# A change to a kernel

A Trainium2 kernel in Tile for eight cores. Each change is traced through the code before it is run; then its result is given, and at the end why.

## The inputs

From the reference program:

~~~python
kernel_name = 'mk_audio_tower_d1_tok_audfeat512_r4_b3d935'
~~~

The reference program's inputs, by name, type and shape, before any split over the cores:

~~~text
x: bfloat16 [64, 125, 64]
L0_tok_W: bfloat16 [128, 320]
L0_tok_b: bfloat16 [128]
L0_tok_gamma: bfloat16 [128]
L0_tok_beta: bfloat16 [128]
L0_attn_Wq: bfloat16 [128, 128]
L0_attn_bq: bfloat16 [128]
L0_attn_Wk: bfloat16 [128, 128]
L0_attn_bk: bfloat16 [128]
L0_attn_Wv: bfloat16 [128, 128]
L0_attn_bv: bfloat16 [128]
L0_attn_Wo: bfloat16 [128, 128]
L0_attn_bo: bfloat16 [128]
L0_ffn_Wr: bfloat16 [128, 4]
L0_ffn_br: bfloat16 [4]
L0_ffn_Wgate: bfloat16 [4, 128, 4]
L0_ffn_bgate: bfloat16 [4, 4]
L0_ffn_W1: bfloat16 [16, 128, 512]
L0_ffn_W3: bfloat16 [16, 128, 512]
L0_ffn_W2: bfloat16 [16, 512, 128]
~~~

## The kernel

This version passes the check below. Parts that the changes do not touch are left out, as marked.

~~~python
import numpy as np
import concourse.bass as bass
from concourse import mybir
F32 = mybir.dt.float32
F16 = mybir.dt.float16
BF = mybir.dt.bfloat16
A = mybir.ActivationFunctionType
O = mybir.AluOpType
X = mybir.AxisListType.X
PSUM = bass.MemoryType.PSUM
NB, T, D, H, E, HID = 8, 121, 128, 8, 16, 512
NT = NB * T
CORES = ("core_a", "core_b", "hbm")
def input_shard_spec():
    return {"x": (CORES, None, None)}
def const_tables():
    c32 = np.zeros((128, 4 * T), np.float32)
    theta = (1.0 / 10000.0 ** (np.arange(0, 16, 2, dtype=np.float32) / 16)).astype(np.float32)
    ang = np.arange(T, dtype=np.float32)[:, None] * theta[None, :]
    ang = np.concatenate([ang, ang], axis=1)
    c32[:, 0:T] = np.tile(np.cos(ang).T, (8, 1))
    c32[:, T:2 * T] = np.tile(np.sin(ang).T, (8, 1))
    c16 = np.zeros((128, 128 + 512), np.float16)
    c16[:, 0:128] = np.eye(128)
    for g in range(4):
        for k in range(4):
            c16[32 * g + k, 128 + 128 * k:128 + 128 * (k + 1)] = 1.0
    c16b = np.zeros((128, 128 + 128 + 48 + 48 * 32), np.float16)
    c16b[:, 0:128] = np.arange(128)[:, None] < np.arange(128)[None, :]
    c16b[:, 128:256] = np.arange(128)[None, :]
    c16b[:, 256:304] = np.arange(48)[None, :]
    tok = np.arange(8)[None, :, None, None] * 128 + np.arange(128)[:, None, None, None]
    c16b[:, 304:] = np.broadcast_to(tok, (128, 8, 4, 48)).reshape(128, -1)
    c16c = np.zeros((128, 1024), np.float16)
    c16c[:] = np.arange(1024)[None, :]
    r32 = np.zeros((128, 16 + 16 + 128), np.float32)
    r32[:, 0:16] = np.arange(16) * 128
    r32[:, 16:32] = 15 * 128 - np.arange(16) * 128
    r32[:, 32:160] = np.tile(np.arange(16) * 128 + 1, 8)
    return c32, c16, c16b, c16c, r32
def kernel(tc, ins, outs):
    nc = tc.nc
    W = {k[3:]: v for k, v in ins.items() if k != "x"}
    c32n, c16n, c16bn, c16cn, r32n = const_tables()
    c16bd = nc.inline_tensor(c16bn, name="tab_f16b")
    c16cd = nc.inline_tensor(c16cn, name="tab_f16c")
    r32d = nc.inline_tensor(r32n, name="tab_r32")
    c32d = nc.inline_tensor(c32n, name="tab_f32")
    c16d = nc.inline_tensor(c16n, name="tab_f16")
    with tc.tile_pool(name="sb", bufs=1) as sb, tc.tile_pool(name="wk", bufs=2) as wk, \
            tc.tile_pool(name="dr", bufs=1, space=bass.MemoryType.DRAM) as dr, \
            tc.tile_pool(name="ps", bufs=1, space=PSUM) as ps:
        def pmm(shape, dt=F32):
            return ps.tile(shape, dt, name="mm", tag="mm", bufs=2)
        def ptr(shape, dt=F32):
            return ps.tile(shape, dt, name="tr", tag="tr", bufs=1)
        def dram(h, off, ap):
# ... lines 58 to 99 stand in the diff
        nc.vector.tensor_copy(out=idb[:], in_=id16)
        id32 = sb.tile([128, 128], F32, name="id32")
        nc.vector.tensor_copy(out=id32[:], in_=id16)
        ones = sb.tile([1, 512], BF, name="ones")
        nc.vector.memset(ones[:], 1.0)
        nc.scalar.preload_act_table_set("natural_log_exp_and_others")
        wT = sb.tile([128, 3, 128], BF, name="wT")
        for c in range(3):
            pt = ptr([128, 128], BF)
            c0 = (0, 128, 192)[c]
            nc.tensor.transpose(pt[:], wt[:, c0:c0 + 128], idb[:])
            nc.scalar.copy(wT[:, c, :], pt[:])
        xT = sb.tile([128, NB, 124], BF, name="xT")
        for hf in range(2):
            pt = pmm([128, 4, 124], BF)
            for j in range(4):
                nc.tensor.transpose(pt[:, j, :], xw[:, hf * 4 + j, :], idb[:124, :124])
            nc.vector.tensor_copy(out=xT[:, hf * 4:hf * 4 + 4, :], in_=pt[:])
        stat = sb.tile([128, 12], F32, name="stat")
        for hf in range(2):
            py = pmm([128, 4, T])
# ... lines 121 to 137 stand in the diff
            for j in range(4):
                b = hf * 4 + j
                nc.tensor.matmul(py[:T, j, :], xT[:, b, 0:T], wT[:, 0, :], start=True, stop=False)
                nc.tensor.matmul(py[:T, j, :], xT[:, b, 2:T + 2], wT[:, 1, :], start=False, stop=False)
                nc.tensor.matmul(py[:T, j, :], xT[64:128, b, 3:T + 3], wT[64:128, 2, :], start=False, stop=False)
                nc.tensor.matmul(py[:T, j, :], ones[0:1, 0:T], rows[0:1, 0, :], start=False, stop=True)
            nc.scalar.activation(h[:T, hf * 4:hf * 4 + 4, :], py[:T], A.Relu)
        w16 = sb.tile([128, 2, 128], F16, name="w16")
        nc.gpsimd.tensor_copy(out=w16[:, 0, :], in_=wqkv[:, 0, :])
        wqv = wqkv[:, 0, :].rearrange("p (h s d) -> p h s d", h=8, s=2)
        wrv = w16[:, 1, :].rearrange("p (h s d) -> p h s d", h=8, s=2)
        nc.gpsimd.tensor_scalar(out=wrv[:, :, 0, :], in0=wqv[:, :, 1, :], scalar1=-1.0, scalar2=None, op0=O.mult)
        nc.gpsimd.tensor_copy(out=wrv[:, :, 1, :], in_=wqv[:, :, 0, :])
        brow = sb.tile([1, 3, 128], F16, name="brow")
        bqv = rows[0:1, 1, :].rearrange("p (h s d) -> p h s d", h=8, s=2)
        brv = brow[0:1, 0, :].rearrange("p (h s d) -> p h s d", h=8, s=2)
        nc.gpsimd.tensor_scalar(out=brv[:, :, 0, :], in0=bqv[:, :, 1, :], scalar1=-1.0, scalar2=None, op0=O.mult)
        nc.gpsimd.tensor_copy(out=brv[:, :, 1, :], in_=bqv[:, :, 0, :])
        wve = sb.tile([128, 2, 128], F16, name="wve")
        bve = sb.tile([1, 2, 128], F16, name="bve")
        nc.gpsimd.memset(wve[:], 0.0)
        nc.gpsimd.memset(bve[:], 0.0)
        wvv = wqkv[:, 1, :].rearrange("p (g s d) -> p g s d", g=4, s=2)
        bvv = rows[0:1, 2, :].rearrange("p (g s d) -> p g s d", g=4, s=2)
        for s in range(2):
            nc.gpsimd.tensor_copy(out=wve[:, s, :].rearrange("p (g s d) -> p g s d", g=4, s=2)[:, :, s, :],
                                  in_=wvv[:, :, s, :])
            nc.gpsimd.tensor_copy(out=bve[:, s, :].rearrange("p (g s d) -> p g s d", g=4, s=2)[:, :, s, :],
                                  in_=bvv[:, :, s, :])
        wv17 = sb.tile([128, H, 17], F16, name="wv17")
        bv17 = sb.tile([1, H, 17], F16, name="bv17")
        nc.gpsimd.memset(wv17[:], 0.0)
        nc.gpsimd.memset(bv17[:], 1.0)
        nc.gpsimd.tensor_copy(out=wv17[:, :, 0:16], in_=wqkv[:, 1, :].rearrange("p (h d) -> p h d", h=8))
        nc.gpsimd.tensor_copy(out=bv17[:, :, 0:16], in_=rows[0:1, 2, :].rearrange("p (h d) -> p h d", h=8))
        wo16 = sb.tile([128, 128], F16, name="wo16")
# ... lines 174 to 179 stand in the diff
            nc.scalar.activation(out, var, A.Ln, bias=eps[:out.shape[0], 0:1])
            nc.scalar.activation(out, out, A.Exp, scale=-0.5)
        mv = sb.tile([128, 2], F32, name="mv")
        nc.vector.bn_aggr(out=mv[:], in_=gst[:].rearrange("p a b -> p (a b)"))
        ss = sb.tile([128, 4], F32, name="ss")
        rsqrt(ss[:, 0:1], mv[:, 1:2])
        nc.vector.tensor_tensor(out=ss[:, 1:2], in0=ss[:, 0:1], in1=gb32[:, 0:1], op=O.mult)
        nc.vector.tensor_tensor(out=ss[:, 2:3], in0=mv[:, 0:1], in1=ss[:, 1:2], op=O.mult)
        nc.vector.tensor_tensor(out=ss[:, 3:4], in0=gb32[:, 1:2], in1=ss[:, 2:3], op=O.subtract)
        pb = ptr([128, 2, 128])
        nc.tensor.matmul(pb[:, 0, :], ss[:, 1:2].to_broadcast([128, 128]), id32[:], start=True, stop=True)
        nc.tensor.matmul(pb[:, 1, :], ss[:, 3:4].to_broadcast([128, 128]), id32[:], start=True, stop=True)
        sbb = sb.tile([128, 2, 128], F32, name="sbb")
        nc.scalar.copy(sbb[:], pb[:])
        hx = sb.tile([128, NB, D], F32, name="hx")
        st1 = sb.tile([128, NB, 6], F32, name="st1")
        ma1 = sb.tile([128, NB, 2], F32, name="ma1")
        r1 = sb.tile([128, NB, 4], F32, name="r1")
# ... lines 198 to 249 stand in the diff
                nc.tensor.matmul(pv[:], xnT[:, b * T:b * T + 128], wv17[:].rearrange("p a b -> p (a b)"),
# ... lines 251 to 281 stand in the diff
                    for s in range(2):
                        k = j * 2 + s
                        nc.tensor.matmul(sT[:, k, :], vT[rs, s, b * T:b * T + 128], qT[rs, b * T:(b + 1) * T],
# ... lines 285 to 303 stand in the diff
            nc.vector.tensor_tensor(out=on[:T].rearrange("p a h d -> p (a h) d"),
# ... lines 305 to 310 stand in the diff
            oT = wk.tile([128, 2, 128], F16, name="oT")
            nc.scalar.copy(oT[:, :, 0:T], pt[:, :, 0:T])
            pw = pmm([128, 2, D])
            for j in range(2):
                nc.tensor.matmul(pw[:T, j, :], oT[:, j, 0:T], wo16[:], start=True, stop=False)
                nc.tensor.matmul(pw[:T, j, :], ones[0:1, 0:T], rows[0:1, 3, :], start=False, stop=True)
            bs = slice(bp * 2, bp * 2 + 2)
            nc.vector.tensor_tensor(out=h1[:T, bs, :], in0=pw[:T], in1=hx[:T, bs, :], op=O.add)
            for b in range(bp * 2, bp * 2 + 2):
                nc.vector.bn_stats(out=st2[:T, b, :], in_=h1[:T, b, :])
                nc.vector.bn_aggr(out=ma2[:T, b, :], in_=st2[:T, b, :])
# ... lines 322 to 341 stand in the diff
        ex = sb.tile([128, NG, 4], F32, name="ex")
        e2 = sb.tile([128, NG, 4], F32, name="e2")
        msk = sb.tile([128, NG, 4], F32, name="msk")
        def col(i):
            return m1[:T, :, i:i + 1]
        def bc(i):
            return m1[:T, :, i:i + 1].to_broadcast([T, NG, 4])
        V = nc.vector
        V.tensor_reduce(out=col(0), in_=l4, axis=X, op=O.max)
        V.tensor_tensor(out=ex[:T], in0=l4, in1=bc(0), op=O.subtract)
        nc.scalar.activation(ex[:T], ex[:T], A.Exp)
        tie = sb.tile([128, 4], mybir.dt.uint32, name="tie")
        for i in range(4):
            nc.gpsimd.memset(tie[:, i:i + 1], 3 - i)
        exi = ex[:T].bitcast(mybir.dt.uint32)
        V.tensor_single_scalar(out=exi, in_=exi, scalar=0xFFFFFFFC, op=O.bitwise_and)
        V.tensor_tensor(out=exi, in0=exi, in1=tie[:T].unsqueeze(1).to_broadcast([T, NG, 4]), op=O.bitwise_or)
        V.tensor_reduce(out=col(1), in_=ex[:T], axis=X, op=O.add)
        V.tensor_reduce(out=col(2), in_=ex[:T], axis=X, op=O.max)
        V.tensor_tensor(out=msk[:T], in0=ex[:T], in1=bc(2), op=O.is_lt)
        V.tensor_tensor(out=e2[:T], in0=ex[:T], in1=msk[:T], op=O.mult)
        V.tensor_reduce(out=col(3), in_=e2[:T], axis=X, op=O.max)
        V.tensor_tensor(out=col(4), in0=col(2), in1=col(3), op=O.add)
        V.tensor_scalar(out=col(5), in0=col(1), scalar1=0.9, scalar2=None, op0=O.mult)
        V.tensor_tensor(out=col(7), in0=col(4), in1=col(5), op=O.is_gt)
        V.tensor_tensor(out=col(5), in0=col(4), in1=col(5), op=O.is_le)
        V.tensor_tensor(out=col(3), in0=col(3), in1=col(5), op=O.mult)
        V.tensor_tensor(out=col(4), in0=col(2), in1=col(3), op=O.add)
        V.scalar_tensor_tensor(out=col(4), in0=col(1), scalar=1e-9, in1=col(4), op0=O.mult, op1=O.add)
        V.reciprocal(col(6), col(4))
        V.tensor_tensor(out=col(7), in0=col(7), in1=col(2), op=O.mult)
        V.tensor_tensor(out=col(7), in0=col(7), in1=col(3), op=O.add)
        V.tensor_tensor(out=msk[:T], in0=ex[:T], in1=bc(7), op=O.is_ge)
        V.tensor_tensor(out=e2[:T], in0=ex[:T], in1=msk[:T], op=O.mult)
        V.tensor_tensor(out=e2[:T], in0=e2[:T], in1=bc(6), op=O.mult)
        tw = sb.tile([128, NB, 4, 4], F32, name="tw")
        e2v = e2[:T].rearrange("p (b g) e -> p b g e", g=5)
        gw = sb.tile([128, NB, 4], F32, name="gw")
        V.tensor_scalar(out=gw[:T], in0=e2v[:, :, 0, :], scalar1=0.5, scalar2=None, op0=O.mult)
        for b in range(NB):
            V.tensor_tensor(out=tw[:T, b], in0=e2v[:, b, 1:5, :],
                            in1=gw[:T, b].unsqueeze(2).to_broadcast([T, 4, 4]), op=O.mult)
        KT, KS = 48, 24
        I32 = mybir.dt.int32
        tri = c16b[:T, 0:128]
        i128 = c16b[:T, 128:256]
        i48 = c16b[:T, 256:304]
        tokt = c16b[:T, 304:304 + 1536].rearrange("p (a k) -> p a k", k=48)
        ones16 = sb.tile([128, 128], F16, name="ones16")
        nc.gpsimd.memset(ones16[:], 1.0)
        twf = tw[:T].rearrange("p b g e -> p b (g e)")
        mk = sb.tile([128, NB, E], F16, name="mk")
        V.tensor_single_scalar(out=mk[:T], in_=twf, scalar=0.0, op=O.is_gt)
        prk = pmm([128, NB + 1, E])
# ... lines 396 to 398 left out
        for b in range(NB - 1):
            nc.tensor.matmul(prk[:, b + 1:NB, :], ones16[:T],
                             mk[:T, b:b + 1, :].to_broadcast([T, NB - 1 - b, E]), start=False, stop=(b == NB - 2))
        cni = sb.tile([128, E], I32, name="cni")
        ov = sb.tile([128, 3, E], F32, name="ov")
        V.tensor_scalar(out=cni[:], in0=prk[:, NB, :], scalar1=127.0, scalar2=128.0, op0=O.add, op1=O.max)
        V.tensor_single_scalar(out=cni[:], in_=cni[:], scalar=7, op=O.arith_shift_right)
        V.tensor_scalar(out=ov[:, 0, :], in0=cni[:], scalar1=-1.0, scalar2=128.0, op0=O.add, op1=O.mult)
        V.tensor_tensor_scan(out=ov[:, 1, :], data0=ones16[:, 0:E], data1=ov[:, 0, :], initial=0.0, op0=O.mult, op1=O.add)
        V.tensor_tensor(out=ov[:, 2, :], in0=ov[:, 1, :], in1=ov[:, 0, :], op=O.subtract)
        V.tensor_tensor(out=ov[:, 2, :], in0=ov[:, 2, :], in1=r32[:, 16:32], op=O.add)
        eof = sb.tile([1, 32, E], F32, name="eof")
        eo = sb.tile([1, 33], F32, name="eo")
        eoi = sb.tile([1, 33], I32, name="eoi")
        ovb = sb.tile([1, E], F32, name="ovb")
        V.tensor_scalar(out=ovb[:], in0=ov[0:1, 1, :], scalar1=1.0 / 128, scalar2=None, op0=O.mult)
        V.tensor_tensor(out=eof[:], in0=ovb[:].unsqueeze(1).to_broadcast([1, 32, E]),
                        in1=c16b[0:1, 256:288].unsqueeze(2).to_broadcast([1, 32, E]), op=O.is_le)
        V.tensor_reduce(out=eo[0:1, 0:32], in_=eof[:], axis=X, op=O.add)
        V.tensor_copy(out=eo[0:1, 32:33], in_=ovb[0:1, E - 1:E])
        V.tensor_scalar(out=eoi[0:1, 0:32], in0=eo[0:1, 0:32], scalar1=float(E - 1), scalar2=None, op0=O.min)
        V.tensor_copy(out=eoi[0:1, 32:33], in_=eo[0:1, 32:33])
        key = sb.tile([128, NB, E], F32, name="key")
        kg = sb.tile([128, NB, E], F32, name="kg")
        V.tensor_scalar(out=kg[:T], in0=prk[:T, 0:NB, :], scalar1=128.0, scalar2=None, op0=O.is_ge)
        V.tensor_tensor(out=kg[:T], in0=kg[:T], in1=ov[:T, 2, :].unsqueeze(1).to_broadcast([T, NB, E]), op=O.mult)
        V.tensor_tensor(out=key[:T], in0=prk[:T, 0:NB, :], in1=r32[:T, 32:160].rearrange("p (b e) -> p b e", b=NB), op=O.add)
        V.tensor_tensor(out=key[:T], in0=key[:T], in1=kg[:T], op=O.add)
        V.tensor_tensor(out=key[:T], in0=key[:T], in1=mk[:T], op=O.mult)
        kx = sb.tile([128, NB, 8], F32, name="kx")
        for b in range(NB):
            V.max(out=kx[:T, b, :], in_=key[:T, b, :])
        kw = sb.tile([128, NB, 4, E], F32, name="kw")
        for j in range(4):
            V.tensor_tensor(out=kw[:T, :, j, :], in0=key[:T], in1=kx[:T, :, j:j + 1].to_broadcast([T, NB, E]), op=O.is_equal)
            V.tensor_tensor(out=kw[:T, :, j, :], in0=kw[:T, :, j, :], in1=twf, op=O.mult)
        wp = sb.tile([128, NB, 4], F32, name="wp")
        V.tensor_reduce(out=wp[:T], in_=kw[:T], axis=X, op=O.add)
        wph = sb.tile([128, NB, 4], F16, name="wph")
        V.tensor_scalar(out=wph[:T], in0=wp[:T], scalar1=1024.0, scalar2=None, op0=O.mult)
        kd = sb.tile([128, NB, 4], I32, name="kd")
        ki = sb.tile([128, NB, 4], I32, name="ki")
        ks = sb.tile([128, NB * 4], F32, name="ks")
        kt = sb.tile([128, NB * 4], F16, name="kt")
        V.tensor_scalar(out=kd[:T], in0=kx[:T, :, 0:4], scalar1=-1.0, scalar2=None, op0=O.add)
        V.tensor_single_scalar(out=ki[:T], in_=kd[:T], scalar=127, op=O.bitwise_and)
        V.tensor_copy(out=ks[:T], in_=ki[:T].rearrange("p b j -> p (b j)"))
        V.tensor_single_scalar(out=ki[:T], in_=kd[:T], scalar=7, op=O.arith_shift_right)
        V.tensor_copy(out=kt[:T], in_=ki[:T].rearrange("p b j -> p (b j)"))
        ohs = sb.tile([128, NB * 4, 128], F16, name="ohs")
        for i in range(NB * 4):
            V.tensor_scalar(out=ohs[:T, i, :], in0=i128, scalar1=ks[:T, i:i + 1], scalar2=None, op0=O.is_equal)
        oht = sb.tile([128, NB * 4, 2, KT], F16, name="oht")
        oeq = sb.tile([128, NB * 4, KT], F16, name="oeq")
        V.tensor_tensor(out=oeq[:T], in0=kt[:T].unsqueeze(2).to_broadcast([T, NB * 4, KT]),
                        in1=i48.unsqueeze(1).to_broadcast([T, NB * 4, KT]), op=O.is_equal)
        V.tensor_tensor(out=oht[:T, :, 0, :], in0=oeq[:T], in1=tokt, op=O.mult)
        V.tensor_tensor(out=oht[:T, :, 1, :], in0=oeq[:T],
                        in1=wph[:T].rearrange("p b j -> p (b j)").unsqueeze(2).to_broadcast([T, NB * 4, KT]), op=O.mult)
        psl = pmm([128, 2, KT])
        for i in range(NB * 4):
            nc.tensor.matmul(psl[:], ohs[:T, i, :], oht[:T, i], start=(i == 0), stop=(i == NB * 4 - 1))
        sidx = sb.tile([128, KT], mybir.dt.uint32, name="sidx")
        stok = sb.tile([128, KT], F32, name="stok")
        swt = sb.tile([128, KT], F32, name="swt")
        V.tensor_copy(out=sidx[:], in_=psl[:, 0, :])
        V.tensor_copy(out=stok[:], in_=psl[:, 0, :])
        V.tensor_scalar(out=swt[:], in0=psl[:, 1, :], scalar1=1.0 / 1024, scalar2=None, op0=O.mult)
# ... lines 467 to 473 stand in the diff
            if k < E:
                w1k, w3k, w2k = w1[:, k, :], w3[:, k, :], w2[:, k]
            else:
                er = nc.values_load(eoi[0:1, k - E:k - E + 1], engines=[mybir.EngineType.SP], min_val=0, max_val=E - 1)
                wd = wk.tile([128, 3, HID], BF, name="wd", bufs=3)
                nc.sync.dma_start(out=wd[:, 0, :], in_=W["ffn_W1"][bass.ds(er, 1)].rearrange("e d h -> d (e h)"))
# ... lines 480 to 489 stand in the diff
                nc.tensor.matmul(pa[:, c, :], w1k[:, c:HID:4], xgT[:], start=True, stop=True)
            for c in range(4):
                nc.tensor.matmul(pb2[:, c, :], w3k[:, c:HID:4], xgT[:], start=True, stop=True)
            sa = wk.tile([128, 4, 128], BF, name="sa", bufs=3)
            nc.scalar.activation(sa[:], pa[:], A.Silu)
            hT = wk.tile([128, 4, 128], BF, name="hT", bufs=3)
            V.tensor_tensor(out=hT[:], in0=pb2[:], in1=sa[:], op=O.mult)
# ... lines 497 to 515 stand in the diff
        for hf in range(2):
            V.tensor_tensor(out=h1[:T, hf * 4:hf * 4 + 4, :], in0=acc[hf][:T], in1=h1[:T, hf * 4:hf * 4 + 4, :], op=O.add)
        mine = sb.tile([128, NB * D], BF, name="mine")
        nc.vector.memset(mine[96:128], 0.0)
        nc.vector.tensor_copy(out=mine[:T].rearrange("p (b d) -> p b d", b=NB), in_=h1[:T])
        every = sb.tile([128, 8, NB * D], BF, name="every")
        with tc.collective(replica_groups=[list(range(8))], shared_outs=[every[:]], sems=1) as cc:
            (recv,) = cc.sems
            inc = cc.remote_dma_broadcast_einops(every[:], mine[:], remote_sem=recv, repeat="R p f -> S p R f")
            cc.wait_inc(recv, inc, acquire=[every[:]])
        for r in range(8):
            (nc.sync if r % 2 else nc.scalar).dma_start(
                out=outs[0][r * NB:(r + 1) * NB].rearrange("b t d -> t b d"),
                in_=every[:T, r, :].rearrange("p (b d) -> p b d", b=NB))
~~~

## The check

Each version is built for the chip and then run in the instruction-level simulator with its race detector on. The run must end, and the outputs must be finite and agree with the reference within bounds. A version can fail by a data race, a semaphore race, a deadlock, NaN or inf, wrong values, a read of memory that it has not written, or a refusal by the build. The simulator fills memory that was never written with NaN and refuses most reads of bytes that still belong to an earlier tile. Tile gives a tile its slot at its first write; tiles of one tag take their slots in the order in which the code first writes them, while other ready work may be reordered; a deadlock over slots is found when the kernel is built.

## Change 1, to the kernel above

~~~diff
--- before.py
+++ after.py
@@ -58,42 +58,31 @@
             return bass.AP(h[:].tensor if not hasattr(h, "name") else h, off, ap)
         xw = sb.tile([124, NB, 128], BF, name="xw")
         xs = ins["x"][:, :, :]
+        wt = sb.tile([128, 320], BF, name="wt")
+        c16 = sb.tile([128, 640], F16, name="c16")
+        c32 = sb.tile([128, 4 * T], F32, name="c32")
+        tb = sb.tile([128, 1], BF, name="tb")
+        gb = sb.tile([128, 2], BF, name="gb")
+        rows = sb.tile([1, 6, 128], BF, name="rows")
+        wqkv = sb.tile([128, 3, 128], BF, name="wqkv")
+        wrt = sb.tile([128, 20], BF, name="wrt")
+        c16b = sb.tile([128, 128 + 128 + 48 + 48 * 32], F16, name="c16b")
+        c16c = sb.tile([128, 1024], F16, name="c16c")
+        r32 = sb.tile([128, 160], F32, name="r32")
         nc.sync.dma_start(out=xw[:], in_=bass.AP(xs.tensor, xs.offset, [[64, 124], [125 * 64, NB], [1, 128]]))
-        wt = sb.tile([128, 320], BF, name="wt")
         nc.scalar.dma_start(out=wt[:], in_=W["tok_W"][:, :])
-        c16 = sb.tile([128, 640], F16, name="c16")
         nc.scalar.dma_start(out=c16[:], in_=c16d[:, :])
-        c32 = sb.tile([128, 4 * T], F32, name="c32")
+        nc.sync.dma_start(out=tb[:], in_=W["tok_b"][:].unsqueeze(1))
+        nc.gpsimd.dma_start(out=rows[0:1, 0, :], in_=W["tok_b"][:].unsqueeze(0))
+        for i, k in enumerate(["attn_Wq", "attn_Wv", "attn_Wo"]):
+            nc.sync.dma_start(out=wqkv[:, i, :], in_=W[k][:, :])
+        for i, k in enumerate(["attn_bq", "attn_bv", "attn_bo"]):
+            nc.gpsimd.dma_start(out=rows[0:1, 1 + i, :], in_=W[k][:].unsqueeze(0))
+        nc.sync.dma_start(out=gb[:, 0:1], in_=W["tok_gamma"][:].unsqueeze(1))
+        nc.sync.dma_start(out=gb[:, 1:2], in_=W["tok_beta"][:].unsqueeze(1))
         nc.sync.dma_start(out=c32[:], in_=c32d[:, :])
-        rows = sb.tile([1, 6, 128], BF, name="rows")
-        for i, k in enumerate(["tok_b", "attn_bq", "attn_bv", "attn_bo"]):
-            nc.sync.dma_start(out=rows[0:1, i, :], in_=W[k][:].unsqueeze(0))
-        nc.sync.dma_start(out=rows[0:1, 4, 0:4], in_=W["ffn_br"][:].unsqueeze(0))
-        nc.sync.dma_start(out=rows[0:1, 4, 4:20], in_=W["ffn_bgate"][:, :].flatten().unsqueeze(0))
-        gb = sb.tile([128, 2], BF, name="gb")
-        nc.scalar.dma_start(out=gb[:, 0:1], in_=W["tok_gamma"][:].unsqueeze(1))
-        nc.scalar.dma_start(out=gb[:, 1:2], in_=W["tok_beta"][:].unsqueeze(1))
-        wqkv = sb.tile([128, 3, 128], BF, name="wqkv")
-        for i, k in enumerate(["attn_Wq", "attn_Wv", "attn_Wo"]):
-            nc.scalar.dma_start(out=wqkv[:, i, :], in_=W[k][:, :])
-        wrt = sb.tile([128, 20], BF, name="wrt")
-        nc.sync.dma_start(out=wrt[:, 0:4], in_=W["ffn_Wr"][:, :])
-        nc.sync.dma_start(out=wrt[:, 4:20].rearrange("p (g e) -> p g e", g=4),
-                          in_=W["ffn_Wgate"][:, :, :].rearrange("g d e -> d g e"))
-        w1 = sb.tile([128, E, HID], BF, name="w1")
-        w3 = sb.tile([128, E, HID], BF, name="w3")
-        w2 = sb.tile([128, E, 4, D], BF, name="w2")
-        for e0 in range(0, E, 4):
-            nc.sync.dma_start(out=w1[:, e0:e0 + 4, :], in_=W["ffn_W1"][e0:e0 + 4].rearrange("e d h -> d e h"))
-            nc.sync.dma_start(out=w3[:, e0:e0 + 4, :], in_=W["ffn_W3"][e0:e0 + 4].rearrange("e d h -> d e h"))
-            nc.sync.dma_start(out=w2[:, e0:e0 + 4, :, :],
-                              in_=W["ffn_W2"][e0:e0 + 4].rearrange("e (p c) d -> p e c d", c=4))
-        c16b = sb.tile([128, 128 + 128 + 48 + 48 * 32], F16, name="c16b")
-        nc.sync.dma_start(out=c16b[:], in_=c16bd[:, :])
-        c16c = sb.tile([128, 1024], F16, name="c16c")
-        nc.sync.dma_start(out=c16c[:], in_=c16cd[:, :])
-        r32 = sb.tile([128, 160], F32, name="r32")
-        nc.sync.dma_start(out=r32[:], in_=r32d[:, :])
+        nc.gpsimd.dma_start(out=rows[0:1, 4, 0:4], in_=W["ffn_br"][:].unsqueeze(0))
+        nc.gpsimd.dma_start(out=rows[0:1, 4, 4:20], in_=W["ffn_bgate"][:, :].flatten().unsqueeze(0))
         x2d = dr.tile([NB * 128, D], F16, name="x2d")
         id16 = c16[:, 0:128]
         idb = sb.tile([128, 128], BF, name="idb")
@@ -121,17 +110,36 @@
             bs = slice(hf * 4, hf * 4 + 4)
             nc.tensor.matmul(py[:], wT[:, 0, :], xT[:, bs, 0:T], start=True, stop=False)
             nc.tensor.matmul(py[:], wT[:, 1, :], xT[:, bs, 2:T + 2], start=False, stop=False)
-            nc.tensor.matmul(py[:], wT[64:128, 2, :], xT[64:128, bs, 3:T + 3], start=False, stop=False)
-            nc.tensor.matmul(py[:].rearrange("p a b -> p (a b)"), rows[0:1, 0, :], ones[0:1, 0:4 * T],
-                             start=False, stop=True)
+            nc.tensor.matmul(py[:], wT[64:128, 2, :], xT[64:128, bs, 3:T + 3], start=False, stop=True)
             yr = wk.tile([128, 4 * T], F32, name="yr")
-            nc.scalar.activation(yr[:], py[:].rearrange("p a b -> p (a b)"), A.Relu)
+            nc.scalar.activation(yr[:], py[:].rearrange("p a b -> p (a b)"), A.Relu, bias=tb[:, 0:1])
             nc.vector.bn_stats(out=stat[:, hf * 6:hf * 6 + 6], in_=yr[:])
         gst = sb.tile([128, 8, 12], F32, name="gst")
         with tc.collective(replica_groups=[list(range(8))], shared_outs=[gst[:]], sems=1) as cc:
             (recv,) = cc.sems
             inc = cc.remote_dma_broadcast_einops(gst[:], stat[:], remote_sem=recv, repeat="R p f -> S p R f")
             cc.wait_inc(recv, inc, acquire=[gst[:]])
+        w1 = sb.tile([128, E, HID], BF, name="w1")
+        w3 = sb.tile([128, E, HID], BF, name="w3")
+        w2 = sb.tile([128, E, 4, D], BF, name="w2")
+        nc.gpsimd.tensor_copy(out=c16b[:, 0:1], in_=gst[:, 0, 0:1])
+        nc.gpsimd.tensor_copy(out=c16c[:, 0:1], in_=gst[:, 0, 0:1])
+        nc.gpsimd.tensor_copy(out=r32[:, 0:1], in_=gst[:, 0, 0:1])
+        nc.gpsimd.tensor_copy(out=wrt[:, 0:20:19], in_=gst[:, 0, 0:2])
+        for w in (w1, w3):
+            nc.gpsimd.tensor_copy(out=w[:, 0:E:4, 0], in_=gst[:, 0, 0:4])
+        nc.gpsimd.tensor_copy(out=w2[:, 0:E:4, 0, 0], in_=gst[:, 0, 0:4])
+        nc.sync.dma_start(out=wrt[:, 0:4], in_=W["ffn_Wr"][:, :])
+        nc.sync.dma_start(out=wrt[:, 4:20].rearrange("p (g e) -> p g e", g=4),
+                          in_=W["ffn_Wgate"][:, :, :].rearrange("g d e -> d g e"))
+        nc.sync.dma_start(out=c16b[:], in_=c16bd[:, :])
+        nc.sync.dma_start(out=c16c[:], in_=c16cd[:, :])
+        nc.sync.dma_start(out=r32[:], in_=r32d[:, :])
+        for e0 in range(0, E, 4):
+            nc.sync.dma_start(out=w1[:, e0:e0 + 4, :], in_=W["ffn_W1"][e0:e0 + 4].rearrange("e d h -> d e h"))
+            nc.sync.dma_start(out=w3[:, e0:e0 + 4, :], in_=W["ffn_W3"][e0:e0 + 4].rearrange("e d h -> d e h"))
+            nc.sync.dma_start(out=w2[:, e0:e0 + 4, :, :],
+                              in_=W["ffn_W2"][e0:e0 + 4].rearrange("e (p c) d -> p e c d", c=4))
         h = sb.tile([128, NB, D], F32, name="h")
         for hf in range(2):
             py = pmm([128, 4, D])
@@ -174,6 +182,11 @@
         nc.gpsimd.tensor_copy(out=wo16[:], in_=wqkv[:, 2, :])
         gb32 = sb.tile([128, 2], F32, name="gb32")
         nc.gpsimd.tensor_copy(out=gb32[:], in_=gb[:])
+        pc = ptr([128, 4])
+        for i, r in enumerate([rows[0:1, 1, :], brow[0:1, 0, :], bve[0:1, 0, :], bve[0:1, 1, :]]):
+            nc.tensor.matmul(pc[:, i:i + 1], r, ones[0:1, 0:1], start=True, stop=True)
+        bcol = sb.tile([128, 4], F32, name="bcol")
+        nc.scalar.copy(bcol[:], pc[:])
         eps = sb.tile([128, 1], F32, name="eps")
         nc.vector.memset(eps[:], 1e-5)
         def rsqrt(out, var):
@@ -198,52 +211,69 @@
         xn = sb.tile([128, NB, D], F16, name="xn")
         xnT = sb.tile([128, NT + 8], F16, name="xnT")
         nc.gpsimd.memset(xnT[:, NT:NT + 8], 0.0)
-        for hf in range(2):
+        qT = sb.tile([128, NT + 8], F16, name="qT")
+        nc.gpsimd.memset(qT[:, NT:NT + 8], 0.0)
+        vT = sb.tile([128, 2, NT + 8], F16, name="vT")
+        nc.gpsimd.memset(vT[:, :, NT:NT + 8], 0.0)
+        vt = sb.tile([128, NB, H * 17], F16, name="vt")
+        h1 = sb.tile([128, NB, D], F32, name="h1")
+        st2 = sb.tile([128, NB, 6], F32, name="st2")
+        ma2 = sb.tile([128, NB, 2], F32, name="ma2")
+        r2 = sb.tile([128, NB, 2], F32, name="r2")
+        x2 = sb.tile([128, NB, D], F16, name="x2")
+        lg = sb.tile([128, NB, 20], F32, name="lg")
+        mxs = [sb.tile([128, 4, 32], F16, name="mx%d" % i) for i in range(2)]
+        for m in mxs:
+            nc.gpsimd.memset(m[:], 0.0)
+        eTs = [[sb.tile([128, 4 * T + 8], F16, name="eT%d_%d" % (i, g)) for g in range(4)] for i in range(2)]
+        for i in range(2):
+            for g in range(4):
+                nc.gpsimd.memset(eTs[i][g][:, 4 * T:4 * T + 8], 0.0)
+        def pre_ln(hf, eng):
             bs = slice(hf * 4, hf * 4 + 4)
-            nc.vector.tensor_tensor(out=h[:T, bs, :], in0=h[:T, bs, :],
-                                    in1=sbb[:T, 0, :].unsqueeze(1).to_broadcast([T, 4, D]), op=O.mult)
-            nc.vector.tensor_tensor(out=h[:T, bs, :], in0=h[:T, bs, :],
-                                    in1=sbb[:T, 1, :].unsqueeze(1).to_broadcast([T, 4, D]), op=O.add)
+            eng.tensor_tensor(out=h[:T, bs, :], in0=h[:T, bs, :],
+                              in1=sbb[:T, 0, :].unsqueeze(1).to_broadcast([T, 4, D]), op=O.mult)
+            eng.tensor_tensor(out=h[:T, bs, :], in0=h[:T, bs, :],
+                              in1=sbb[:T, 1, :].unsqueeze(1).to_broadcast([T, 4, D]), op=O.add)
             for b in range(hf * 4, hf * 4 + 4):
                 nc.vector.bn_stats(out=st1[:T, b, :], in_=h[:T, b, :])
                 nc.vector.bn_aggr(out=ma1[:T, b, :], in_=st1[:T, b, :])
             rsqrt(r1[:T, bs, 0:1], ma1[:T, bs, 1:2])
-            nc.vector.tensor_scalar(out=r1[:T, bs, 1:2], in0=r1[:T, bs, 0:1], scalar1=1.0, scalar2=None, op0=O.add)
             nc.vector.scalar_tensor_tensor(out=r1[:T, bs, 2:3], in0=ma1[:T, bs, 0:1], scalar=-1.0,
                                            in1=r1[:T, bs, 0:1], op0=O.mult, op1=O.mult)
+            nc.gpsimd.tensor_scalar(out=r1[:T, bs, 1:2], in0=r1[:T, bs, 0:1], scalar1=1.0, scalar2=None, op0=O.add)
             pt = pmm([128, 4, T + 1], F16)
             for j in range(4):
                 b = hf * 4 + j
-                nc.vector.tensor_scalar(out=xn[:T, b, :], in0=h[:T, b, :], scalar1=r1[:T, b, 0:1],
-                                        scalar2=r1[:T, b, 2:3], op0=O.mult, op1=O.add)
+                if j % 2 == 0:
+                    nc.vector.tensor_scalar(out=xn[:T, b, :], in0=h[:T, b, :], scalar1=r1[:T, b, 0:1],
+                                            scalar2=r1[:T, b, 2:3], op0=O.mult, op1=O.add)
+                else:
+                    nc.scalar.activation(xn[:T, b, :], h[:T, b, :], A.Identity, bias=r1[:T, b, 2:3], scale=r1[:T, b, 0:1])
+                nc.tensor.transpose(pt[:, j, 0:T], xn[:T, b, :], id16[:T, :T])
+            nc.scalar.copy(xnT[:, hf * 4 * T:(hf + 1) * 4 * T].rearrange("p (a b) -> p a b", a=4), pt[:, :, 0:T])
+            for j in range(4):
+                b = hf * 4 + j
                 nc.gpsimd.tensor_scalar(out=hx[:T, b, :], in0=h[:T, b, :], scalar1=r1[:T, b, 1:2],
                                         scalar2=r1[:T, b, 2:3], op0=O.mult, op1=O.add)
-                nc.tensor.transpose(pt[:, j, 0:T], xn[:T, b, :], id16[:T, :T])
-            nc.scalar.copy(xnT[:, hf * 4 * T:(hf + 1) * 4 * T].rearrange("p (a b) -> p a b", a=4), pt[:, :, 0:T])
-        qT = sb.tile([128, NT], F16, name="qT")
-        vT = sb.tile([128, 2, NT + 8], F16, name="vT")
-        nc.gpsimd.memset(vT[:, :, NT:NT + 8], 0.0)
-        vt = sb.tile([128, NB, H * 17], F16, name="vt")
-        for hf in range(2):
+        def pre_qv(hf):
             ts = slice(hf * 4 * T, (hf + 1) * 4 * T)
             pr = []
             for r in range(2):
                 pq = pmm([128, 4, T])
-                f = pq[:].rearrange("p a b -> p (a b)")
-                nc.tensor.matmul(f, w16[:, r, :], xnT[:, ts], start=True, stop=False)
-                nc.tensor.matmul(f, rows[0:1, 1, :] if r == 0 else brow[0:1, 0, :], ones[0:1, 0:4 * T],
-                                 start=False, stop=True)
+                nc.tensor.matmul(pq[:].rearrange("p a b -> p (a b)"), w16[:, r, :], xnT[:, ts], start=True, stop=True)
                 qq = wk.tile([128, 4, T], F32, name="qq", bufs=4)
-                nc.vector.tensor_tensor(out=qq[:], in0=pq[:],
-                                        in1=c32[:, r * T:(r + 1) * T].unsqueeze(1).to_broadcast([128, 4, T]), op=O.mult)
+                nc.vector.scalar_tensor_tensor(out=qq[:], in0=pq[:], scalar=bcol[:, r:r + 1],
+                                               in1=c32[:, r * T:(r + 1) * T].unsqueeze(1).to_broadcast([128, 4, T]),
+                                               op0=O.add, op1=O.mult)
                 pr.append(qq)
-            nc.gpsimd.tensor_tensor(out=qT[:, ts], in0=pr[0][:].rearrange("p a b -> p (a b)"),
+            nc.vector.tensor_tensor(out=qT[:, ts], in0=pr[0][:].rearrange("p a b -> p (a b)"),
                                     in1=pr[1][:].rearrange("p a b -> p (a b)"), op=O.add)
             for s in range(2):
                 pv = pmm([128, 4 * T])
-                nc.tensor.matmul(pv[:], wve[:, s, :], xnT[:, ts], start=True, stop=False)
-                nc.tensor.matmul(pv[:], bve[0:1, s, :], ones[0:1, 0:4 * T], start=False, stop=True)
-                nc.scalar.copy(vT[:, s, ts], pv[:])
+                nc.tensor.matmul(pv[:], wve[:, s, :], xnT[:, ts], start=True, stop=True)
+                nc.scalar.activation(vT[:, s, ts], pv[:], A.Identity, bias=bcol[:, 2 + s:3 + s])
+        def pre_vt(hf):
             for j in range(4):
                 b = hf * 4 + j
                 pv = pmm([128, H * 17])
@@ -251,31 +281,23 @@
                                  start=True, stop=False)
                 nc.tensor.matmul(pv[:], ones[0:1, 0:128], bv17[:].rearrange("p a b -> p (a b)"), start=False, stop=True)
                 nc.scalar.copy(vt[:T, b, :], pv[:T])
-        h1 = sb.tile([128, NB, D], F32, name="h1")
-        st2 = sb.tile([128, NB, 6], F32, name="st2")
-        ma2 = sb.tile([128, NB, 2], F32, name="ma2")
-        r2 = sb.tile([128, NB, 2], F32, name="r2")
-        x2 = sb.tile([128, NB, D], F16, name="x2")
-        x2T = sb.tile([128, NT + 8], F16, name="x2T")
-        nc.gpsimd.memset(x2T[:, NT:NT + 8], 0.0)
-        lg = sb.tile([128, NB, 20], F32, name="lg")
-        for bp in range(NB // 2):
-            ets = []
+        def att_a(bp):
             for g in range(4):
                 rs = slice(32 * g, 32 * g + 32)
                 s1 = ps.tile([128, 4, T], F32, name="s1", tag="s1", bufs=2)
                 for j in range(2):
                     b = bp * 2 + j
                     for s in range(2):
-                        nc.tensor.matmul(s1[:T, j * 2 + s, :], qT[rs, b * T:(b + 1) * T], vT[rs, s, b * T:(b + 1) * T],
+                        nc.tensor.matmul(s1[:, j * 2 + s, :], qT[rs, b * T:b * T + 128], vT[rs, s, b * T:(b + 1) * T],
                                          start=True, stop=True)
-                mx = wk.tile([128, 4], F16, name="mx", bufs=3)
-                nc.vector.tensor_reduce(out=mx[:T, :], in_=s1[:T], axis=X, op=O.max)
-                pm = ptr([128, T], F16)
-                nc.tensor.transpose(pm[32 * g:32 * g + 4, :], mx[:T, :], id16[:T, :T])
-                mT = wk.tile([128, T], F16, name="mT", bufs=3)
-                nc.vector.tensor_scalar(out=mT[32 * g:32 * g + 4, :], in0=pm[32 * g:32 * g + 4, :], scalar1=-1.0,
-                                        scalar2=None, op0=O.mult)
+                nc.vector.tensor_reduce(out=mxs[bp % 2][:T, g, 0:4], in_=s1[:T], axis=X, op=O.max)
+        def att_b(bp):
+            pm = ptr([128, T], F16)
+            nc.tensor.transpose(pm[:], mxs[bp % 2][:T].rearrange("p g k -> p (g k)"), id16[:T, :T])
+            mT = wk.tile([128, T], F16, name="mT", bufs=2)
+            nc.scalar.activation(mT[:], pm[:], A.Copy, scale=-1.0)
+            for g in range(4):
+                rs = slice(32 * g, 32 * g + 32)
                 sT = ps.tile([128, 4, T], F32, name="sT", tag="sT", bufs=2)
                 for j in range(2):
                     b = bp * 2 + j
@@ -285,19 +307,18 @@
                                          start=True, stop=False)
                         nc.tensor.matmul(sT[:, k, :], c16[32 * g:32 * g + 4, 128 + 128 * k:256 + 128 * k],
                                          mT[32 * g:32 * g + 4, :], start=False, stop=True)
-                eT = wk.tile([128, 4 * T + 8], F16, name="eT", bufs=6)
-                nc.gpsimd.memset(eT[:, 4 * T:4 * T + 8], 0.0)
-                nc.scalar.activation(eT[:T, 0:4 * T], sT[:T].rearrange("p a b -> p (a b)"), A.Exp, scale=0.25)
-                ets.append(eT)
+                nc.scalar.activation(eTs[bp % 2][g][:T, 0:4 * T], sT[:T].rearrange("p a b -> p (a b)"), A.Exp, scale=0.25)
+        ons = {}
+        def att_c1(bp):
             po = ps.tile([128, 2, H, 17], F32, name="po", tag="po", bufs=1)
-            for j in range(2):
-                b = bp * 2 + j
-                for g in range(4):
+            for g in range(4):
+                for j in range(2):
+                    b = bp * 2 + j
                     for s in range(2):
                         k = j * 2 + s
                         hd = 2 * g + s
-                        nc.tensor.matmul(po[:, j, hd, :], ets[g][:T, k * T:k * T + 128], vt[:T, b, hd * 17:hd * 17 + 17],
-                                         start=True, stop=True)
+                        nc.tensor.matmul(po[:, j, hd, :], eTs[bp % 2][g][:T, k * T:k * T + 128],
+                                         vt[:T, b, hd * 17:hd * 17 + 17], start=True, stop=True)
             rc = wk.tile([128, 2, H], F32, name="rc")
             nc.vector.reciprocal(rc[:T], po[:T, :, :, 16])
             on = wk.tile([128, 2, H, 16], F16, name="on")
@@ -305,6 +326,9 @@
                                     in0=po[:T].rearrange("p a h d -> p (a h) d")[:, :, 0:16],
                                     in1=rc[:T].rearrange("p a h -> p (a h)").unsqueeze(2).to_broadcast([T, 16, 16]),
                                     op=O.mult)
+            ons[bp] = on
+        def att_c2(bp):
+            on = ons[bp]
             pt = pmm([128, 2, 128], F16)
             for j in range(2):
                 nc.tensor.transpose(pt[:, j, 0:T], on[:T, j].rearrange("p h d -> p (h d)"), id16[:T, :T])
@@ -322,20 +346,53 @@
             rsqrt(r2[:T, bs, 0:1], ma2[:T, bs, 1:2])
             nc.vector.scalar_tensor_tensor(out=r2[:T, bs, 1:2], in0=ma2[:T, bs, 0:1], scalar=-1.0,
                                            in1=r2[:T, bs, 0:1], op0=O.mult, op1=O.mult)
+            for j in range(2):
+                b = bp * 2 + j
+                if j:
+                    nc.scalar.activation(x2[:T, b, :], h1[:T, b, :], A.Identity, bias=r2[:T, b, 1:2], scale=r2[:T, b, 0:1])
+                else:
+                    nc.vector.tensor_scalar(out=x2[:T, b, :], in0=h1[:T, b, :], scalar1=r2[:T, b, 0:1],
+                                            scalar2=r2[:T, b, 1:2], op0=O.mult, op1=O.add)
+            nc.sync.dma_start(out=x2d[bp * 256:bp * 256 + 256, :].rearrange("(b t) d -> t b d", b=2)[:T],
+                              in_=x2[:T, bs, :])
+        def att_c3(bp):
+            bs = slice(bp * 2, bp * 2 + 2)
             pt = pmm([128, 2, T + 1], F16)
             for j in range(2):
-                b = bp * 2 + j
-                nc.scalar.activation(x2[:T, b, :], h1[:T, b, :], A.Identity, bias=r2[:T, b, 1:2], scale=r2[:T, b, 0:1])
-                nc.tensor.transpose(pt[:, j, 0:T], x2[:T, b, :], id16[:T, :T])
-            nc.vector.tensor_copy(out=x2T[:, bp * 2 * T:(bp + 1) * 2 * T].rearrange("p (a b) -> p a b", a=2), in_=pt[:, :, 0:T])
-            nc.sync.dma_start(out=x2d[bp * 256:bp * 256 + 256, :].rearrange("(b t) d -> t b d", b=2)[:T],
-                              in_=x2[:T, bs, :])
+                nc.tensor.transpose(pt[:, j, 0:T], x2[:T, bp * 2 + j, :], id16[:T, :T])
+            x2T = wk.tile([128, 2, T + 1], F16, name="x2T")
+            nc.scalar.copy(x2T[:, :, 0:T], pt[:, :, 0:T])
             pl = ptr([128, 2, 20])
             for j in range(2):
-                b = bp * 2 + j
-                nc.tensor.matmul(pl[:T, j, :], x2T[:, b * T:b * T + T], wrt[:], start=True, stop=False)
+                nc.tensor.matmul(pl[:T, j, :], x2T[:, j, 0:T], wrt[:], start=True, stop=False)
                 nc.tensor.matmul(pl[:T, j, :], ones[0:1, 0:T], rows[0:1, 4, 0:20], start=False, stop=True)
             nc.vector.tensor_copy(out=lg[:T, bs, :], in_=pl[:T])
+        pre_ln(0, nc.vector)
+        pre_qv(0)
+        att_a(0)
+        pre_ln(1, nc.gpsimd)
+        att_a(1)
+        att_b(0)
+        pre_vt(0)
+        pre_qv(1)
+        att_b(1)
+        att_c1(0)
+        att_a(2)
+        pre_vt(1)
+        att_c2(0)
+        att_b(2)
+        att_c1(1)
+        att_a(3)
+        att_c2(1)
+        att_c3(0)
+        att_b(3)
+        att_c1(2)
+        att_c3(1)
+        att_c2(2)
+        att_c1(3)
+        att_c3(2)
+        att_c2(3)
+        att_c3(3)
         NG = NB * 5
         l4 = lg[:T].rearrange("p b (g e) -> p (b g) e", e=4)
         m1 = sb.tile([128, NG, 8], F32, name="m1")
@@ -467,7 +524,8 @@
         nov = nc.values_load(eoi[0:1, 32:33], min_val=0, max_val=30)
         acc = [ps.tile([128, 4, D], F32, name="acc0", tag="tr", bufs=1),
                ps.tile([128, 4, D], F32, name="acc1", tag="po", bufs=1)]
-        def expert_tile(k):
+        st = {}
+        def stage_load(k):
             xg = wk.tile([128, D], F16, name="xg", bufs=4)
             nc.gpsimd.indirect_dma_start(out=xg[:], out_offset=None, in_=x2d[:, :],
                                          in_offset=bass.IndirectOffsetOnAxis(ap=sidx[:, k:k + 1], axis=0))
@@ -480,10 +538,15 @@
                 nc.sync.dma_start(out=wd[:, 1, :], in_=W["ffn_W3"][bass.ds(er, 1)].rearrange("e d h -> d (e h)"))
                 nc.sync.dma_start(out=wd[:, 2, :], in_=W["ffn_W2"][bass.ds(er, 1)].rearrange("e (p c) d -> p (e c d)", c=4))
                 w1k, w3k, w2k = wd[:, 0, :], wd[:, 1, :], wd[:, 2, :].rearrange("p (c d) -> p c d", c=4)
+            st[k] = [xg, w1k, w3k, w2k]
+        def stage_x(k):
             pt = pmm([128, 128], F16)
-            nc.tensor.transpose(pt[:], xg[:], id16)
+            nc.tensor.transpose(pt[:], st[k][0][:], id16)
             xgT = wk.tile([128, 128], F16, name="xgT", bufs=3)
             nc.scalar.copy(xgT[:], pt[:])
+            st[k].append(xgT)
+        def stage_gu(k):
+            xg, w1k, w3k, w2k, xgT = st[k]
             pa = ps.tile([128, 4, 128], F32, name="pa", tag="s1", bufs=2)
             pb2 = ps.tile([128, 4, 128], F32, name="pb2", tag="sT", bufs=2)
             for c in range(4):
@@ -497,19 +560,36 @@
             qk = wk.tile([128, 8, 128], BF, name="qk", bufs=3)
             V.tensor_scalar(out=qk[:].rearrange("p b t -> p (b t)"), in0=c16c[:], scalar1=stok[:, k:k + 1], scalar2=None,
                             op0=O.is_equal)
+            st[k] += [hT, qk]
+        def stage_down(k):
+            w2k, hT = st[k][3], st[k][5]
             py = pmm([128, D])
             for c in range(4):
                 nc.tensor.matmul(py[:], hT[:, c, :], w2k[:, c, :], start=(c == 0), stop=(c == 3))
             yk = wk.tile([128, D], BF, name="yk", bufs=3)
             nc.scalar.activation(yk[:], py[:], A.Copy, scale=swt[:, k:k + 1])
+            st[k].append(yk)
+        def stage_comb(k):
+            qk, yk = st[k][6], st[k][7]
             for b in range(NB):
-                nc.tensor.matmul(acc[b // 4][:, b % 4, :], qk[:, b, :], yk[:], start=(k == 0 and b % 4 == 0), stop=(k == KS - 1 and b % 4 == 3))
-        for k in range(KS):
-            expert_tile(k)
+                nc.tensor.matmul(acc[b // 4][:, b % 4, :], qk[:, b, :], yk[:], start=(k == 0 and b % 4 == 0),
+                                 stop=(k == KS - 1 and b % 4 == 3))
+        def run(k0, k1):
+            for k in range(k0, k1 + 4):
+                if k < k1:
+                    stage_load(k)
+                if k0 <= k - 1 < k1:
+                    stage_x(k - 1)
+                if k0 <= k - 2 < k1:
+                    stage_gu(k - 2)
+                if k0 <= k - 3 < k1:
+                    stage_down(k - 3)
+                if k0 <= k - 4 < k1:
+                    stage_comb(k - 4)
+        run(0, KS)
         def more(k):
             with tc.If(nov > k - E):
-                for kk in range(k, min(k + 4, 46)):
-                    expert_tile(kk)
+                run(k, min(k + 4, 46))
                 if k + 4 < 46:
                     more(k + 4)
         more(KS)
~~~

### Trace

1. The hunks in order.
 - Loads: `wt` to `r32` are declared first. DMAs move among SP, ACT and POOL. New `tb` [128,1] BF.
 - Conv: the bias matmul goes and `bias=tb[:, 0:1]` comes in. The loads of `w1`, `w3`, `w2`, `wrt`, `c16b`, `c16c` and `r32` move behind the collective, each after a small POOL copy from `gst`.
 - `pc` (tag `tr`) and `bcol`: bias columns.
 - `qT` gains 8 columns. New `mxs`, `eTs`. The loops become `pre_ln`, `pre_qv`, `pre_vt`.
 - `att_a`, `att_b`, `att_c1`, `att_c2`, `att_c3`, with tags `s1`, `sT`, `po`, `mm`, `tr`. `s1` is now written over all 128 partitions.
 - A hand-made call order of these functions.
 - Experts split into stages with `st[k]` and `run(k0, k1)`. Their `wk` tags keep their `bufs`.

2. Gating copies. `wrt[:, 0:20:19]` names columns 0 and 19, two elements, against `gst[:, 0, 0:2]`. `w[:, 0:E:4, 0]` names rows 0, 4, 8, 12, four elements, against `gst[:, 0, 0:4]`. All are in SBUF, so POOL may touch them. Each DMA that follows overwrites the touched bytes: column 0 of `wrt` by the `0:4` load, column 19 by the `4:20` load, and each expert group by its own `e0` load. Tile orders the write after the copy. Nothing of `gst` survives.

3. Conv bias. `py` has output channels on partitions, and `tb` is `tok_b` with one value per partition, so relu(y + b) is unchanged. The third matmul now has `stop=True`. Is a BF bias legal? The Trainium skill, on the ScalarE activation tables, says bias and scale may be per-partition SBUF pointers and names bf16 and fp32 together; it states no refusal of a bf16 bias. A small doubt about the builder stays.

4. `pc`. Each matmul has K=1, `r` [1,128] stationary and `ones[0:1, 0:1]` moving, giving `pc[:, i:i+1]`. Four `start=True` matmuls share a bank. The PSUM page of the Trainium skill says that clears bits and not data, and none of the four accumulates, so the four columns stand. Their writers (`rows` 1, `brow` 0, `bve` 0 and 1) are all earlier in the code. `pc` is copied out before `pb` takes the single `tr` slot.

5. Q and V arithmetic. (pq + bcol) * cos, and the same for the rotated half with sin, equals the old bias matmul followed by the product. `vT` gets `bcol[:, 2 + s]`, the column of `bve[0:1, s]`. These agree.

6. Maxima. `mxs[i]` is zeroed, then columns `g, 0:4` of rows :T are written. The transpose puts element (g, k) on partition 32g + k, where `mT[32 * g:32 * g + 4, :]` reads it. Reuse: `att_a(2)` writes `mxs[0]` after `att_b(0)`; `att_a(3)` writes `mxs[1]` after `att_b(1)`. Closed.

7. `eTs`. The last read is k=3: 363 to 490, within 492 columns; 484 to 491 are memset. `att_b(2)` follows `att_c1(0)` and `att_b(3)` follows `att_c1(1)`. Closed by the call list.

8. Reads of 128 columns against the new order. With T=121 a slice `b * T:b * T + 128` takes 7 columns of the next batch. Half 0 is columns 0 to 483, half 1 is 484 to 967, and the tail 968 to 975 is memset. Such reads are tested:
 - `pre_vt(0)`, b=3: `xnT` 363 to 490. `pre_ln(1)` is called before `pre_vt(0)`, so 484 to 490 are written.
 - `att_b(0)`, b=1: `vT` 121 to 248, half 0.
 - `att_b(1)`, b=3: `vT` 363 to 490. `pre_qv(1)` is called just before `att_b(1)`. Written.
 - `att_a(0)`, b=1: `qT` 121 to 248, half 0, from `pre_qv(0)`.
 - `att_a(1)`, b=3: `qT[rs, b*T:b*T + 128]` is `qT[rs, 363:491]`. Who has written 484 to 490?

9. The writers of `qT` are the memset of 968 to 975 and `pre_qv(hf)` with `ts` = 0:484 or 484:968. The calls run `pre_qv(0)`, `att_a(0)`, `pre_ln(1)`, `att_a(1)`, `att_b(0)`, `pre_vt(0)`, `pre_qv(1)`. So at `att_a(1)` columns 484 to 490 have no writer. Could the scheduler put `pre_qv(1)` first? Its write of `qT` comes later in code order and overlaps the read, so Tile keeps it behind the read. The read is premature on every schedule.

10. Does it matter, as those columns land only in partitions 121 to 127 of `s1`, and the reduce reads `s1[:T]`? No final value is spoiled. The matmul nevertheless takes seven unwritten columns as stationary operand; `qT` is a `bufs=1` tile with no earlier holder under its name, and the simulator holds NaN there. The old code read `qT[rs, b * T:(b + 1) * T]`, which stayed inside its batch. The added memset of columns 968 to 975 serves only rows 121 to 127 for b=7, so unread result rows are still meant to come from written bytes. The check names a read of unwritten memory as a failure.

11. Expert stages. `qk` is live from `stage_gu` to `stage_comb`: k-4, k-3, k-2, three slots, enough. `xg` has 4, and needs 2. `wd` has `bufs=3`, while `stage_load(k)` comes before `stage_down(k-3)`, so four are live in code order. Does that lock? The DMA of `wd(19)` waits for `stage_down(16)`, which needs `wd(16)`, `hT(16)` and an `mm` slot. `stage_x(18)` and `stage_gu(17)`, written between, need nothing from tile 19. So SP waits and PE goes on; no cycle. Inside one `If` block up to four tiles run, with the same argument for the fourth.

12. Accumulators. `acc` starts at `k == 0` and stops at `KS - 1`; comb runs in rising k, so the first `start` still comes first. Tiles after `KS` add with `start=False`, as before.

13. `ons`: `on` has `bufs=2`, and `att_c1(2)` comes after `att_c2(0)` and `att_c2(1)`. `x2T` is local to `att_c3`. Both close.

14. Forecast: the certain fault is the read of `qT` columns 484 to 490 by `att_a(1)`, before `pre_qv(1)`. It should show as a read of memory that was never written, possibly reported as NaN on the way. The BF bias is a lesser doubt.

Verdict before the run: it reads memory that it has not written, or goes out of bounds (chance of passing: 12 in 100).

### Result

The version read memory that it had not written, or went out of bounds.

~~~text
concourse.bass_interp.WorkerFailure: Worker process crashed during simulation: 1 (exit code 1), 2 (exit code 1), 3 (exit code 1), 4 (exit code 1), 5 (exit code 1), 6 (exit code 1), 7 (exit code 1), 8 (exit code 1)
Worker 1 raised RuntimeError: Attempt to read data for sbuf tensor qT_303 (id: 50) accessed memory that's partially uninitialized
(The other workers' errors are in this exception's `raised`, and on stderr.)
~~~

## Trying a fix

Steps 8 to 10 found this fault. The tensor `qT_303` is `qT`, and "partially uninitialized" fits columns 484 to 490 in `att_a(1)`; 303 and id 50 are labels. A repair can write them before that read. Clearing them keeps both the 128-column operand and the call order.

~~~diff
--- before.py
+++ after.py
@@ -214,4 +214,5 @@
         qT = sb.tile([128, NT + 8], F16, name="qT")
         nc.gpsimd.memset(qT[:, NT:NT + 8], 0.0)
+        nc.gpsimd.memset(qT[:, 4 * T:4 * T + 8], 0.0)
         vT = sb.tile([128, 2, NT + 8], F16, name="vT")
         nc.gpsimd.memset(vT[:, :, NT:NT + 8], 0.0)
~~~

Columns 484 to 491 hold zeros before `att_a(1)` reads up to 490, and `pre_qv(1)` overwrites them only after that read. The zeros reach rows 121 to 127 of `s1`, which nothing reads. No space is added. The other batch-crossing reads have writers. What remains is a fault hidden behind this one, in the expert stages with three `wd` slots or in the values; that risk is moderate. Chance of passing: 83 in 100.

The patched version passed the check.

The pass confirms that `qT` columns 484 to 490 were the bytes refused and that the check finds no second fault behind them; the patched version was not run on a chip. It removes the unwritten read at the price of one small POOL memset. It changes no output value, since the zeros reach only rows of `s1` that nothing reads; it is needed for the check. The change keeps its 128-column operand and its call order. `pre_vt(0)` and `att_b(1)` also read across the half boundary and are safe only through the call order, so a reordering that puts one of them before the writer of the second half would need a like memset for `xnT` or `vT`, or a read that stays inside its batch.

## Why change 1 failed

The rule comes from the message and the stated check: a matmul's read of its operands must find every byte written, even where the result rows it feeds are not read.

On a chip (not run) the stale columns would fill only rows 121 to 127 of `s1`, since stationary columns become output partitions. The reduce reads `s1[:T]`, so the result would not change. In the original kernel the read was `qT[rs, b * T:(b + 1) * T]`, inside its own batch, which protected it.

The trace in hindsight. The forecast was right and reached the real cause. Steps 8 and 9 decided the case and hold, and step 10 rightly separated the checker's refusal from the unharmed rows. The patched version leaves the BF `bias=tb[:, 0:1]` of step 3, the `wd` buffers of step 11 and the gating copies of step 2 as they were, so its pass settles those doubts for the build and the simulator only. Step 14's alternative, NaN on the way, did not occur: the read itself was refused. Step 9 leaned on Tile keeping a later write behind an earlier overlapping read, and the failure agrees with that.

To carry over. When a loop over all batches is split into halves and interleaved, check each read that runs past its own batch into the next, as `b * T:b * T + 128` does, against the call order of the half that writes those columns.
